# A change to a kernel

A Trainium2 kernel in Tile for eight cores. Each change is traced through the code before it is run; then its result is given, and at the end why.

## The reference

~~~python
import numpy as np
import jax
import jax.numpy as jnp
def _softmax(x, axis=-1):
    return jax.nn.softmax(x, axis=axis)
def _gelu(x):
    return jax.nn.gelu(x, approximate=True)
def _silu(x):
    return jax.nn.silu(x)
def _sigmoid(x):
    return jax.nn.sigmoid(x)
def _layernorm(x, axis=-1, eps=1e-05):
    m = jnp.mean(x, axis=axis, keepdims=True)
    v = jnp.var(x, axis=axis, keepdims=True)
    return (x - m) / jnp.sqrt(v + eps)
def _scatter_add(tgt, idx, src, axis=0):
    return tgt.at[idx].add(src)
def _segment_sum(src, seg, n):
    return jax.ops.segment_sum(src, seg, n)
kernel_name = 'mk_seq_postln_d1_jaxref_r4_e8eba2'
def setup_float32(seed: int=0):
    np.random.seed(seed)
    _w = jnp.asarray
    def _L0_attn_setup():
        import jax, jax.numpy as jnp
        import numpy as np
        B, N, D, BS = (2, 1024, 512, 64)
        def rms_norm(x):
            eps = jnp.asarray(jnp.finfo(x.dtype).eps, x.dtype)
            return x * jax.lax.rsqrt(jnp.mean(x * x, axis=-1, keepdims=True) + eps)
        def la_kernel(q, k, v, bs):
            b, n, d = q.shape
            T = n // bs
            qc = q.reshape(b, T, bs, d).transpose(1, 0, 2, 3)
            kc = k.reshape(b, T, bs, d).transpose(1, 0, 2, 3)
            vc = v.reshape(b, T, bs, d).transpose(1, 0, 2, 3)
            mask = jnp.tril(jnp.ones((bs, bs), q.dtype))
            def step(kv, qkv):
                qt, kt, vt = qkv
                s = jnp.einsum('bid,bjd->bij', qt, kt) * mask
                ot = jnp.einsum('bij,bjd->bid', s, vt) + jnp.einsum('bid,bde->bie', qt, kv)
                kv = kv + jnp.einsum('bjd,bje->bde', kt, vt)
                return (kv, ot)
            kv0 = jnp.zeros((b, d, d), q.dtype)
            _, o = jax.lax.scan(step, kv0, (qc, kc, vc))
            return o.transpose(1, 0, 2, 3).reshape(b, n, d)
        key = jax.random.key(0)
        ks = jax.random.split(key, 6)
        scale = 0.02
        x = jax.random.normal(ks[0], (B, N, D), jnp.float32)
        Wq = jax.random.normal(ks[1], (D, D), jnp.float32) * scale
        Wk = jax.random.normal(ks[2], (D, D), jnp.float32) * scale
        Wv = jax.random.normal(ks[3], (D, D), jnp.float32) * scale
        Wg = jax.random.normal(ks[4], (D, D), jnp.float32) * scale
        Wp = jax.random.normal(ks[5], (D, D), jnp.float32) * scale
        return {'x': x, 'Wq': Wq, 'Wk': Wk, 'Wv': Wv, 'Wg': Wg, 'Wp': Wp}
    _L0_attn_in = _L0_attn_setup()
    def _L0_ffn_setup():
        import jax, jax.numpy as jnp
        import numpy as np
        D_MODEL = 512
        D_EXPERT = 2048
        EPS = 1e-08
        def ternary_quant(w):
            scale = jnp.mean(jnp.abs(w)) + EPS
            q = jnp.clip(jnp.round(w / scale), -1.0, 1.0) * scale
            return w + jax.lax.stop_gradient(q - w)
        key = jax.random.key(0)
        k_x, k_up, k_gate, k_down = jax.random.split(key, 4)
        std_in = 1.0 / np.sqrt(D_MODEL)
        std_exp = 1.0 / np.sqrt(D_EXPERT)
        return {'x': jax.random.normal(k_x, (4, 512, D_MODEL), dtype=jnp.float32), 'W_up': jax.random.normal(k_up, (D_EXPERT, D_MODEL), dtype=jnp.float32) * std_in, 'W_gate': jax.random.normal(k_gate, (D_EXPERT, D_MODEL), dtype=jnp.float32) * std_in, 'W_down': jax.random.normal(k_down, (D_MODEL, D_EXPERT), dtype=jnp.float32) * std_exp}
    _L0_ffn_in = _L0_ffn_setup()
    _d = {'L0_attn_x': _L0_attn_in['x'], 'L0_attn_Wq': _L0_attn_in['Wq'], 'L0_attn_Wk': _L0_attn_in['Wk'], 'L0_attn_Wv': _L0_attn_in['Wv'], 'L0_attn_Wg': _L0_attn_in['Wg'], 'L0_attn_Wp': _L0_attn_in['Wp'], 'L0_ffn_W_up': _L0_ffn_in['W_up'], 'L0_ffn_W_gate': _L0_ffn_in['W_gate'], 'L0_ffn_W_down': _L0_ffn_in['W_down']}
    _x0 = _d['L0_attn_x']
    _d['L0_attn_x'] = jax.random.normal(jax.random.fold_in(jax.random.key(0), 1), (1, 4096, 512), dtype=_x0.dtype)
    del _x0
    return _d
def reference_float32(L0_attn_x, L0_attn_Wq, L0_attn_Wk, L0_attn_Wv, L0_attn_Wg, L0_attn_Wp, L0_ffn_W_up, L0_ffn_W_gate, L0_ffn_W_down):
    def _L0_attn_ref(x, Wq, Wk, Wv, Wg, Wp):
        import jax, jax.numpy as jnp
        import numpy as np
        B, N, D, BS = (2, 1024, 512, 64)
        def rms_norm(x):
            eps = jnp.asarray(jnp.finfo(x.dtype).eps, x.dtype)
            return x * jax.lax.rsqrt(jnp.mean(x * x, axis=-1, keepdims=True) + eps)
        def la_kernel(q, k, v, bs):
            b, n, d = q.shape
            T = n // bs
            qc = q.reshape(b, T, bs, d).transpose(1, 0, 2, 3)
            kc = k.reshape(b, T, bs, d).transpose(1, 0, 2, 3)
            vc = v.reshape(b, T, bs, d).transpose(1, 0, 2, 3)
            mask = jnp.tril(jnp.ones((bs, bs), q.dtype))
            def step(kv, qkv):
                qt, kt, vt = qkv
                s = jnp.einsum('bid,bjd->bij', qt, kt) * mask
                ot = jnp.einsum('bij,bjd->bid', s, vt) + jnp.einsum('bid,bde->bie', qt, kv)
                kv = kv + jnp.einsum('bjd,bje->bde', kt, vt)
                return (kv, ot)
            kv0 = jnp.zeros((b, d, d), q.dtype)
            _, o = jax.lax.scan(step, kv0, (qc, kc, vc))
            return o.transpose(1, 0, 2, 3).reshape(b, n, d)
        xn = rms_norm(x)
        q = jax.nn.silu(jnp.einsum('bnd,od->bno', xn, Wq))
        k = jax.nn.silu(jnp.einsum('bnd,od->bno', xn, Wk))
        v = jax.nn.silu(jnp.einsum('bnd,od->bno', xn, Wv))
        g = jax.nn.sigmoid(jnp.einsum('bnd,od->bno', xn, Wg))
        o = la_kernel(q, k, v, BS) * g
        return jnp.einsum('bnd,od->bno', o, Wp)
    def _L0_ffn_ref(x, W_up, W_gate, W_down):
        import jax, jax.numpy as jnp
        import numpy as np
        D_MODEL = 512
        D_EXPERT = 2048
        EPS = 1e-08
        def ternary_quant(w):
            scale = jnp.mean(jnp.abs(w)) + EPS
            q = jnp.clip(jnp.round(w / scale), -1.0, 1.0) * scale
            return w + jax.lax.stop_gradient(q - w)
        wu = ternary_quant(W_up)
        wg = ternary_quant(W_gate)
        wd = ternary_quant(W_down)
        up = jnp.einsum('bsd,ed->bse', x, wu)
        gate = jnp.einsum('bsd,ed->bse', x, wg)
        hidden = jax.nn.silu(up) * gate
        return jnp.einsum('bse,de->bsd', hidden, wd)
    x = L0_attn_x
    x = _layernorm(x + _L0_attn_ref(x, L0_attn_Wq, L0_attn_Wk, L0_attn_Wv, L0_attn_Wg, L0_attn_Wp), axis=-1)
    x = _layernorm(x + _L0_ffn_ref(x, L0_ffn_W_up, L0_ffn_W_gate, L0_ffn_W_down), axis=-1)
    return x
_drawn_inputs = setup_float32
def setup_float32(seed=0):
    import zlib
    import numpy as np
    out = dict(_drawn_inputs(seed))
    spreads = {}
    factors = {}
    for name, (base, spread) in spreads.items():
        noise = np.random.default_rng([zlib.crc32(name.encode()), seed]).standard_normal(out[name].shape)
        drawn = base * np.exp(spread * noise) if base else spread * noise
        out[name] = jnp.asarray(drawn.astype(out[name].dtype))
    for name, factor in factors.items():
        out[name] = (out[name] * factor).astype(out[name].dtype)
    return out
def setup_inputs():
    return {k: jnp.asarray(v).astype(jnp.bfloat16) for k, v in setup_float32(0).items()}
def reference(**inputs):
    out = reference_float32(**{k: v.astype(jnp.float32) for k, v in inputs.items()})
    return jax.tree.map(lambda v: v.astype(jnp.bfloat16), out)
~~~

## The kernel

This version passes the check below.

~~~python
from contextlib import ExitStack
import concourse.bass as bass
import concourse.tile as tile
from concourse import mybir
from concourse.libnrt import PhysicalAddress, get_dma_mask_from_physical, logical_to_physical_core_id
AF = mybir.ActivationFunctionType
ALU = mybir.AluOpType
AX = mybir.AxisListType
ET = mybir.EngineType
F32 = mybir.dt.float32
BF16 = mybir.dt.bfloat16
I32 = mybir.dt.int32
MESH = ("core_a", "core_b", "hbm")
GROUPS = [list(range(8))]
RMS_EPS = 1.1920928955078125e-07
LN_EPS = 1e-5
Q_EPS = 1e-8
MAGIC = float(0x5F3759DF)
def input_shard_spec():
    return {
        "L0_attn_x": (None, MESH, None),
        "L0_attn_Wg": (("core_a", "core_b"), "hbm"),
        "L0_attn_Wp": (("core_a", "core_b"), "hbm"),
        "L0_ffn_W_up": (MESH, None),
        "L0_ffn_W_gate": (MESH, None),
        "L0_ffn_W_down": (None, MESH),
    }
def kernel(tc, ins, outs):
    nc = tc.nc
    x_d = ins["L0_attn_x"]
    out_d = outs[0]
    P = 128
    H = 256
    with (
        tc.sbuf_pool(name="sb", bufs=1) as sb,
        tc.sbuf_pool(name="wk", bufs=2) as wk,
        tc.psum_pool(name="ptp", bufs=2) as ptp,
        tc.psum_pool(name="pmm", bufs=6) as pmm,
        tc.manual_schedule(engines={ET.PE, ET.Activation, ET.DVE, ET.SP, ET.Pool}),
        ExitStack() as stack,
    ):
        def S(shape, dt, name, tag=None):
            return sb.tile(shape, dt, name=name, tag=tag or name)
        def mm_tile():
            return pmm.tile([P, 512], F32, name="mm")
        def tp_tile():
            return ptp.tile([P, 1024], BF16, name="tp")
        xT = S([P, 4, 512], BF16, "xT")
        wT = {n: S([P, 4, 512], BF16, f"w{n}T") for n in "kvq"}
        gp_nat = S([P, 2, 256], BF16, "gp_nat")
        gp_loc = S([P, 2, 2, P], BF16, "gp_loc")
        ugT = S([P, 2, 4, 256], BF16, "ugT")
        dT = S([P, 2, 512], BF16, "dT")
        x_sb = S([P, 4, 512], BF16, "x_sb")
        xv = x_d[0].rearrange("(t p) d -> p t d", p=P)
        nc.sync.dma_start(out=x_sb[:, 0:2, :], in_=xv[:, 0:2, :])
        for c in (0, H):
            nc.sync.dma_start_transpose(out=wT["k"][:, :, c : c + H], in_=ins["L0_attn_Wk"][c : c + H, :])
        nc.sync.dma_start_transpose(out=xT[:, :, H:512], in_=x_d[0][H:512, :])
        nc.sync.dma_start_transpose(out=wT["v"][:], in_=ins["L0_attn_Wv"][:, :])
        nc.sync.dma_start(out=x_sb[:, 2:4, :], in_=xv[:, 2:4, :])
        nc.sync.dma_start_transpose(out=wT["q"][:], in_=ins["L0_attn_Wq"][:, :])
        nc.sync.dma_start_transpose(out=ugT[:, 0], in_=ins["L0_ffn_W_up"][:, :])
        nc.sync.dma_start_transpose(out=ugT[:, 1], in_=ins["L0_ffn_W_gate"][:, :])
        nc.sync.dma_start_transpose(out=dT[:], in_=ins["L0_ffn_W_down"][:, :])
        warm = S([P, 512], BF16, "warm")
        nc.vector.memset(warm[:], 0.0)
        tiny = S([P, 1], F32, "tiny")
        nc.vector.memset(tiny[:], 1.0)
        eps = S([P, 1], F32, "eps")
        nc.vector.memset(eps[:], LN_EPS)
        eps4 = S([P, 1], F32, "eps4")
        nc.vector.memset(eps4[:], 4.0 * LN_EPS)
        nc.scalar.activation(out=tiny[:], in_=tiny[:], func=AF.Silu)
        ident = S([P, P], BF16, "ident")
        nc.gpsimd.memset(ident[:], 1.0)
        nc.gpsimd.affine_select(out=ident[:], in_=ident[:], compare_op=ALU.is_equal, fill=0.0, base=0, pattern=[[1, P]], channel_multiplier=-1)
        ident2 = S([P, P], BF16, "ident2")
        nc.vector.tensor_scalar(out=ident2[:], in0=ident[:], scalar1=2.0, scalar2=None, op0=ALU.mult)
        ones = S([P, P], BF16, "ones")
        nc.vector.memset(ones[:], 1.0)
        c_red = S([P, 16], F32, "c_red")
        nc.vector.memset(c_red[:], 1.0 / (16.0 * 1048576.0))
        c_one = S([16, P], F32, "c_one")
        nc.vector.memset(c_one[:], 1.0)
        sc_loc = S([16, 4], F32, "sc_loc")
        nc.vector.memset(sc_loc[:], 0.0)
        cmask = S([P, 3 * P], BF16, "cmask")
        sc_all = S([16, 8, 4], F32, "sc_all")
        gp_all = [S([P, 8, 2, P], BF16, f"{n}_all") for n in "gp"]
        ug_loc = [S([P, 1024], BF16, f"ug_loc{i}") for i in range(2)]
        ug_all = [S([P, 8, 1024], BF16, f"ug_all{i}") for i in range(2)]
        dn_loc = S([P, 1024], BF16, "dn_loc")
        dn_all = S([P, 8, 1024], BF16, "dn_all")
        kv_loc = S([P, 2048], BF16, "kv_loc")
        kv_rcv = S([P, 2048], BF16, "kv_rcv")
        pf_loc = S([P, 2048], BF16, "pf_loc")
        pf_rcv = S([P, 2048], BF16, "pf_rcv")
        o_loc = [S([P, 512], BF16, f"o_loc{t}") for t in range(4)]
        o_rcv = [S([P, 7, 512], BF16, f"o_rcv{t}") for t in range(4)]
        nc.gpsimd.memset(cmask[:], 1.0)
        for b in (0, 2):
            nc.gpsimd.affine_select(out=cmask[:, b * P : (b + 1) * P], in_=cmask[:, b * P : (b + 1) * P], compare_op=ALU.is_ge, fill=0.0, base=0, pattern=[[1, P]], channel_multiplier=-1)
        nc.gpsimd.memset(pf_loc[:, 0:H], 0.0)
        def ln_mv(parts):
            mv = wk.tile([P, 2], F32, name="mv")
            st = wk.tile([P, len(parts), 6], F32, name="st", tag=f"st{len(parts)}")
            for j, z in enumerate(parts):
                nc.vector.bn_stats(out=st[:, j, :], in_=z)
            nc.vector.bn_aggr(out=mv[:], in_=st[:].rearrange("p a b -> p (a b)"))
            return mv
        def ln_rstd(mv, e):
            y = wk.tile([P, 1], F32, name="y")
            nc.scalar.activation(out=y[:], in_=mv[:, 1:2], func=AF.Abs_reciprocal_sqrt, bias=e[:])
            return y
        def ln_nmr(mv, y):
            nb = wk.tile([P, 1], F32, name="nb")
            nc.vector.scalar_tensor_tensor(out=nb[:], in0=mv[:, 0:1], scalar=-1.0, in1=y[:], op0=ALU.mult, op1=ALU.mult)
            return nb
        def ln_dve(out, z, mv, y):
            nc.vector.tensor_scalar(out=out, in0=z, scalar1=mv[:, 0:1], scalar2=y[:], op0=ALU.subtract, op1=ALU.mult)
        def ln_act(out, z, nb, y):
            nc.scalar.activation(out=out, in_=z, func=AF.Identity, scale=y[:], bias=nb[:])
        def tr4(dst_tile, srcs):
            for i, s in enumerate(srcs):
                nc.tensor.transpose(dst_tile[:, i * P : (i + 1) * P], s, ident[:])
        def evac(eng, out, in_):
            if eng == "a":
                nc.scalar.copy(out=out, in_=in_)
            else:
                nc.vector.tensor_copy(out=out, in_=in_)
        wps = mm_tile()
        def warm_up(n):
            for _ in range(n):
                nc.tensor.matmul(wps[:], lhsT=warm[:, 0:P], rhs=warm[:], start=True, stop=True)
        warm_up(5)
        ss = S([P, 4], F32, "ss")
        msq = S([P, 4], F32, "msq")
        rx = S([P, 4], F32, "rx")
        k_sb = S([P, 4, 512], BF16, "k_sb")
        v_sb = S([P, 4, 512], BF16, "v_sb")
        def x_sq(t):
            junk = wk.tile([P, 512], BF16, name="junk")
            nc.scalar.activation(out=junk[:], in_=x_sb[:, t, :], func=AF.Square, scale=512.0**-0.5, accum_out=ss[:, t : t + 1])
        def x_bn(t):
            st = wk.tile([P, 6], F32, name="st_x")
            mv = wk.tile([P, 2], F32, name="mv_x")
            nc.vector.bn_stats(out=st[:], in_=x_sb[:, t, :])
            nc.vector.bn_aggr(out=mv[:], in_=st[:])
            nc.vector.scalar_tensor_tensor(out=ss[:, t : t + 1], in0=mv[:, 0:1], scalar=mv[:, 0:1], in1=mv[:, 1:2], op0=ALU.mult, op1=ALU.add)
        def x_r(h):
            c = slice(2 * h, 2 * h + 2)
            w = wk.tile([P, 2], F32, name="rs_t")
            nc.vector.tensor_scalar(out=msq[:, c], in0=ss[:, c], scalar1=RMS_EPS, scalar2=None, op0=ALU.add)
            nc.vector.tensor_scalar(out=rx[:, c].bitcast(I32), in0=msq[:, c].bitcast(I32), scalar1=-0.5, scalar2=MAGIC, op0=ALU.mult, op1=ALU.add)
            for _ in range(2):
                nc.vector.tensor_tensor(out=w[:], in0=rx[:, c], in1=rx[:, c], op=ALU.mult)
                nc.vector.scalar_tensor_tensor(out=w[:], in0=w[:], scalar=-0.5, in1=msq[:, c], op0=ALU.mult, op1=ALU.mult)
                nc.vector.scalar_tensor_tensor(out=rx[:, c], in0=w[:], scalar=1.5, in1=rx[:, c], op0=ALU.add, op1=ALU.mult)
        def proj(nm, t):
            ps = mm_tile()
            for kd in range(4):
                nc.tensor.matmul(ps[:], lhsT=xT[:, kd, t * P : (t + 1) * P], rhs=wT[nm][:, kd, :], start=kd == 0, stop=kd == 3)
            return ps
        def silu(dst, t, ps):
            nc.scalar.activation(out=dst[:, t, :], in_=ps[:], func=AF.Silu, scale=rx[:, t : t + 1])
        def x_tr(t):
            tp = tp_tile()
            tr4(tp, [x_sb[:, t, kd * P : (kd + 1) * P] for kd in range(4)])
            nc.vector.tensor_copy(out=xT[:, :, t * P : (t + 1) * P], in_=tp[:, 0:512].rearrange("p (k n) -> p k n", k=4))
        x_sq(0)
        x_sq(1)
        x_tr(0)
        x_tr(1)
        kp = [mm_tile() for _ in range(4)]
        def k_proj(t, lo, hi):
            for kd in range(4):
                nc.tensor.matmul(kp[t][:, lo:hi], lhsT=xT[:, kd, t * P : (t + 1) * P], rhs=wT["k"][:, kd, lo:hi], start=kd == 0, stop=kd == 3)
        for c in (0, H):
            for t in (0, 1):
                k_proj(t, c, c + H)
        x_r(0)
        for t in (2, 3):
            k_proj(t, 0, 512)
        for t in (0, 1):
            silu(k_sb, t, kp[t])
        for i, n in enumerate("gp"):
            nc.scalar.dma_start(out=gp_nat[:, i, :], in_=ins[f"L0_attn_W{n}"][:, :])
        x_sq(2)
        x_bn(3)
        x_r(1)
        vp = [proj("v", 0), proj("v", 1)]
        for t in (0, 1):
            silu(v_sb, t, vp[t])
        for t in (2, 3):
            silu(k_sb, t, kp[t])
        kT = S([P, 4, 4, P], BF16, "kT", tag="wkT")
        nc.sync.dma_start_transpose(out=kT[:].rearrange("p t k n -> p (t k) n"), in_=k_sb[:].rearrange("p t d -> p (t d)"))
        dg = S([P, 512], BF16, "dg")
        rb = S([P, 512], BF16, "rb")
        xnT = S([P, 4, 512], BF16, "xnT")
        for t in range(4):
            nc.vector.tensor_scalar(out=dg[:, t * P : (t + 1) * P], in0=ident[:], scalar1=rx[:, t : t + 1], scalar2=None, op0=ALU.mult)
        vp += [proj("v", 2), proj("v", 3)]
        for t in (2, 3):
            silu(v_sb, t, vp[t])
        gtp = tp_tile()
        tr4(gtp, [gp_nat[:, i, k * P : (k + 1) * P] for i in range(2) for k in range(2)])
        rps = mm_tile()
        nc.tensor.matmul(rps[:], lhsT=ones[:], rhs=dg[:], start=True, stop=True)
        nc.vector.tensor_copy(out=rb[:], in_=rps[:])
        for kd in range(4):
            nc.vector.tensor_tensor(out=xnT[:, kd, :], in0=xT[:, kd, :], in1=rb[:], op=ALU.mult)
        kva = S([P, 2048], BF16, "kva")
        def kv_half(h):
            for kd in range(4):
                ps = mm_tile()
                for t in (2 * h, 2 * h + 1):
                    nc.tensor.matmul(ps[:], lhsT=k_sb[:, t, kd * P : (kd + 1) * P], rhs=v_sb[:, t, :], start=t == 2 * h, stop=t == 2 * h + 1)
                sl = slice(kd * 512, (kd + 1) * 512)
                if h == 0:
                    nc.scalar.copy(out=kva[:, sl], in_=ps[:])
                else:
                    nc.vector.tensor_tensor(out=kv_loc[:, sl], in0=ps[:], in1=kva[:, sl], op=ALU.add)
        ssw = S([P, 3], F32, "ssw")
        def abs_sum(i, w):
            nc.vector.tensor_reduce(out=ssw[:, i : i + 1], in_=w.rearrange("p a b -> p (a b)"), axis=AX.X, op=ALU.add, apply_absolute_value=True)
        nc.vector.tensor_copy(out=gp_loc[:].rearrange("p a k o -> p (a k o)"), in_=gtp[:, 0:512])
        cc = stack.enter_context(tc.collective(
            replica_groups=GROUPS,
            shared_outs=[sc_all[:], gp_all[0][:], gp_all[1][:], ug_all[0][:], ug_all[1][:], dn_all[:], kv_rcv[:], pf_rcv[:], *[o[:] for o in o_rcv]],
            sems=12,
        ))
        sem = list(cc.sems)
        def bcast(dst, src, s, **kw):
            inc = cc.remote_dma_broadcast_einops(dst, src, remote_sem=sem[s], **kw)
            cc.wait_inc(sem[s], inc, acquire=[dst])
        kv_half(0)
        kv_half(1)
        bcast(kv_rcv[:], kv_loc[:], 2, rearrange="R p (S f) -> S p (R f)", sizes={"S": 8})
        bcast(gp_all[0][:].rearrange("p r k o -> p r (k o)"), gp_loc[:, 0].rearrange("p k o -> p (k o)"), 0, repeat="R p f -> S p R f")
        for i, w in enumerate((ugT[:, 0], ugT[:, 1], dT[:])):
            abs_sum(i, w)
        def tern(eng, dst, src, i):
            pos = wk.tile([P, 4, P], BF16, name="pos", tag=f"pos{eng is nc.gpsimd}")
            neg = wk.tile([P, 4, P], BF16, name="neg", tag=f"neg{eng is nc.gpsimd}")
            eng.tensor_scalar(out=pos[:], in0=src, scalar1=thr[:, i : i + 1], scalar2=None, op0=ALU.is_gt)
            eng.tensor_scalar(out=neg[:], in0=src, scalar1=nthr[:, i : i + 1], scalar2=None, op0=ALU.is_lt)
            eng.tensor_tensor(out=dst, in0=pos[:], in1=neg[:], op=ALU.subtract)
        qT = S([P, 4, 512], BF16, "qT")
        tg = S([P, 4, 512], BF16, "tg")
        def proj_t(i, ot):
            ps = mm_tile()
            for kd in range(4):
                w = wT["q"][:, kd, ot * P : (ot + 1) * P] if i == 0 else gp_all[0][:, 2 * ot + kd // 2, kd % 2, :]
                nc.tensor.matmul(ps[:], lhsT=w, rhs=xnT[:, kd, :], start=kd == 0, stop=kd == 3)
            if i == 0:
                nc.scalar.activation(out=qT[:, ot, :], in_=ps[:], func=AF.Silu)
            else:
                nc.scalar.activation(out=tg[:, ot, :], in_=ps[:], func=AF.Tanh, scale=0.5)
        for ot in range(4):
            proj_t(0, ot)
        sps = [mm_tile(), mm_tile()]
        for kds in ((0, 1, 2), (3,)):
            for h in range(2):
                b = h * H
                for kd in kds:
                    nc.tensor.matmul(sps[h][:, 0:H], lhsT=kT[:, 2 * h, kd, :], rhs=qT[:, kd, b : b + H], start=kd == 0, stop=False)
                    nc.tensor.matmul(sps[h][:, H : H + P], lhsT=kT[:, 2 * h + 1, kd, :], rhs=qT[:, kd, b + P : b + H], start=False, stop=kd == 3)
        sh1 = S([P, 8, H], BF16, "sh1", tag="og0")
        sh2 = S([P, 8, H], BF16, "sh2", tag="wvT")
        kr = kv_rcv[:].rearrange("p (r f) -> p r f", r=8)
        pl = pf_loc[:].rearrange("p (r f) -> p r f", r=8)
        nc.vector.tensor_copy(out=sh1[:, 0], in_=kr[:, 0])
        nc.vector.tensor_tensor(out=sh1[:, 1:7], in0=kr[:, 1:7], in1=kr[:, 0:6], op=ALU.add)
        nc.vector.tensor_copy(out=pl[:, 1:3], in_=sh1[:, 0:2])
        scp = mm_tile()
        nc.tensor.matmul(scp[:16, 0:3], lhsT=c_red[:], rhs=ssw[:], start=True, stop=True)
        nc.vector.tensor_copy(out=sc_loc[:, 0:3], in_=scp[:16, 0:3])
        bcast(sc_all[:], sc_loc[:], 1, repeat="R p c -> S p R c")
        nc.vector.tensor_tensor(out=sh2[:, 2:7], in0=sh1[:, 2:7], in1=sh1[:, 0:5], op=ALU.add)
        nc.vector.tensor_copy(out=pl[:, 3:5], in_=sh2[:, 2:4])
        nc.vector.tensor_tensor(out=pl[:, 5:6], in0=sh2[:, 4:5], in1=kr[:, 0:1], op=ALU.add)
        nc.vector.tensor_tensor(out=pl[:, 6:7], in0=sh2[:, 5:6], in1=sh1[:, 1:2], op=ALU.add)
        nc.vector.tensor_tensor(out=pl[:, 7:8], in0=sh2[:, 6:7], in1=sh2[:, 2:3], op=ALU.add)
        bcast(pf_rcv[:], pf_loc[:], 3, rearrange="R p (S f) -> S p (R f)", sizes={"S": 8})
        bcast(gp_all[1][:].rearrange("p r k o -> p r (k o)"), gp_loc[:, 1].rearrange("p k o -> p (k o)"), 7, repeat="R p f -> S p R f")
        sT = []
        for h in range(2):
            s = S([P, 3 * P], BF16, f"sT{h}")
            nc.vector.tensor_tensor(out=s[:], in0=sps[h][:, 0 : 3 * P], in1=cmask[:], op=ALU.mult)
            sT.append(s)
        for ot in range(3):
            proj_t(1, ot)
        sbp = mm_tile()
        nc.tensor.matmul(sbp[:, 0:32], lhsT=c_one[:], rhs=sc_all[:].rearrange("p r c -> p (r c)"), start=True, stop=True)
        scl = S([P, 4], F32, "scl")
        thr = S([P, 4], F32, "thr")
        nthr = S([P, 4], F32, "nthr")
        sgd = S([P, 1], F32, "sgd")
        nc.vector.tensor_reduce(out=scl[:], in_=sbp[:, 0:32].rearrange("p (r c) -> p c r", c=4), axis=AX.X, op=ALU.add)
        nc.vector.tensor_scalar(out=scl[:], in0=scl[:], scalar1=Q_EPS, scalar2=None, op0=ALU.add)
        nc.vector.tensor_scalar(out=thr[:], in0=scl[:], scalar1=0.5, scalar2=None, op0=ALU.mult)
        nc.vector.tensor_scalar(out=nthr[:], in0=scl[:], scalar1=-0.5, scalar2=None, op0=ALU.mult)
        nc.vector.tensor_tensor(out=sgd[:], in0=scl[:, 1:2], in1=scl[:, 2:3], op=ALU.mult)
        def ug_tern(eng, et):
            for i in range(2):
                tern(eng, ug_loc[et][:, i * 512 : (i + 1) * 512].rearrange("p (k e) -> p k e", k=4), ugT[:, i, :, et * P : (et + 1) * P], i)
            bcast(ug_all[et][:], ug_loc[et][:], 4 + et, repeat="R p f -> S p R f")
        ug_tern(nc.vector, 0)
        ug_tern(nc.gpsimd, 1)
        proj_t(1, 3)
        nc.scalar.activation(out=tiny[:], in_=tiny[:], func=AF.Abs_reciprocal_sqrt)
        og = S([P, 4, 512], BF16, "og", tag="kv_loc")
        pf2 = S([P, 2048], BF16, "pf2")
        po = {}
        def pv(h, *prs):
            for pr in prs:
                ps = mm_tile()
                po[h, pr] = ps
                for e2 in range(2):
                    et = 2 * pr + e2
                    c = e2 * H
                    nc.tensor.matmul(ps[:, c : c + H], lhsT=v_sb[:, 2 * h, et * P : (et + 1) * P], rhs=sT[h][:, 0:H], start=e2 == 0, stop=False)
                    nc.tensor.matmul(ps[:, c + P : c + H], lhsT=v_sb[:, 2 * h + 1, et * P : (et + 1) * P], rhs=sT[h][:, H : H + P], start=False, stop=False)
        def inter(h, pr):
            st = (pf_rcv, pf2)[h]
            ps = po[h, pr]
            for e2 in range(2):
                et = 2 * pr + e2
                c = e2 * H
                for kd in range(4):
                    nc.tensor.matmul(ps[:, c : c + H], lhsT=st[:, kd * 512 + et * P : kd * 512 + (et + 1) * P], rhs=qT[:, kd, h * H : (h + 1) * H], start=False, stop=e2 == 1 and kd == 3)
        def gate(h, pr):
            nc.vector.scalar_tensor_tensor(
                out=og[:, 2 * pr : 2 * pr + 2, h * H : (h + 1) * H],
                in0=tg[:, 2 * pr : 2 * pr + 2, h * H : (h + 1) * H],
                scalar=1.0,
                in1=po[h, pr][:].rearrange("p (e n) -> p e n", e=2),
                op0=ALU.add,
                op1=ALU.mult,
            )
        x1 = S([P, 4, 512], BF16, "x1")
        x1T = S([P, 4, 512], BF16, "x1T")
        zp = [None] * 4
        def out_proj(t, *ets):
            if 0 in ets:
                zp[t] = mm_tile()
                if t == 1:
                    nc.tensor.matmul(zp[t][:], lhsT=ident2[:], rhs=x_sb[:, t, :], start=True, stop=False)
            for et in ets:
                nc.tensor.matmul(zp[t][:], lhsT=og[:, et, t * P : (t + 1) * P], rhs=gp_all[1][:, et // 2 :: 2, et % 2, :], start=t != 1 and et == 0, stop=et == 3)
        def resid(t):
            z = wk.tile([P, 512], F32, name="z")
            nc.vector.scalar_tensor_tensor(out=z[:], in0=x_sb[:, t, :], scalar=2.0, in1=zp[t][:], op0=ALU.mult, op1=ALU.add)
            return z
        def x1_tr(t, eng):
            tp = tp_tile()
            tr4(tp, [x1[:, t, kd * P : (kd + 1) * P] for kd in range(4)])
            evac(eng, x1T[:, :, t * P : (t + 1) * P], tp[:, 0:512].rearrange("p (k n) -> p k n", k=4))
        pv(0, 0, 1)
        for pr in range(2):
            inter(0, pr)
            gate(0, pr)
        nc.vector.tensor_tensor(out=pf2[:], in0=pf_rcv[:], in1=kva[:], op=ALU.add)
        pv(1, 0)
        out_proj(0, 0, 1, 2, 3)
        out_proj(1, 0, 1, 2, 3)
        z0 = resid(0)
        mv0 = ln_mv([z0[:]])
        y0 = ln_rstd(mv0, eps4)
        mv1 = ln_mv([zp[1][:]])
        nb0 = ln_nmr(mv0, y0)
        ln_act(x1[:, 0, :], z0[:], nb0, y0)
        y1 = ln_rstd(mv1, eps4)
        pv(1, 1)
        inter(1, 0)
        gate(1, 0)
        nb1 = ln_nmr(mv1, y1)
        ln_act(x1[:, 1, :], zp[1][:], nb1, y1)
        inter(1, 1)
        gate(1, 1)
        x1_tr(0, "a")
        out_proj(2, 0, 1)
        out_proj(3, 0, 1)
        x1_tr(1, "a")
        out_proj(2, 2, 3)
        out_proj(3, 2, 3)
        z2 = resid(2)
        z3 = resid(3)
        mv2 = ln_mv([z2[:]])
        y2 = ln_rstd(mv2, eps4)
        mv3 = ln_mv([z3[:]])
        y3 = ln_rstd(mv3, eps4)
        ln_dve(x1[:, 2, :], z2[:], mv2, y2)
        ln_dve(x1[:, 3, :], z3[:], mv3, y3)
        hT = [S([P, 4, 512], BF16, f"hT{i}", tag=n) for i, n in enumerate(("wkT", "wvT", "xT", "xnT"))]
        def up_gate(j, lo, hi):
            R, et = j % 8, j // 8
            n = hi - lo
            pu = mm_tile()
            if n <= H:
                pg, gu = pu[:, n : 2 * n], pu[:, 0:n]
            else:
                pg_ = mm_tile()
                pg, gu = pg_[:, 0:n], pu[:, 0:n]
            for i, ps in enumerate((gu, pg)):
                for kd in range(4):
                    off = (i * 4 + kd) * P
                    nc.tensor.matmul(ps, lhsT=ug_all[et][:, R, off : off + P], rhs=x1T[:, kd, lo:hi], start=kd == 0, stop=kd == 3)
            su = wk.tile([P, 512], BF16, name="su")
            nc.scalar.activation(out=su[:, 0:n], in_=gu, func=AF.Silu, scale=scl[:, 0:1])
            nc.vector.scalar_tensor_tensor(out=hT[j // 4][:, j % 4, lo:hi], in0=pg, scalar=sgd[:], in1=su[:, 0:n], op0=ALU.mult, op1=ALU.mult)
        NA = 8
        def a_blk(i, k, g):
            return hT[2 * (1 - k) + g][:, :, i * P : (i + 1) * P]
        def b_blk(k, n):
            c = (1 - k) * 512 + n * H
            return dn_all[:, :, c : c + H]
        A_SUM = [(7, (0, 1), (1, 1), ALU.subtract), (5, (0, 0), (0, 1), ALU.add), (1, (0, 0), (1, 1), ALU.add), (2, (1, 0), (1, 1), ALU.add), (6, (1, 0), (0, 0), ALU.subtract)]
        B_SUM = [(3, (0, 1), (1, 1), ALU.subtract), (4, (1, 0), (0, 0), ALU.subtract), (1, (0, 0), (1, 1), ALU.add), (7, (1, 0), (1, 1), ALU.add), (6, (0, 0), (0, 1), ALU.add)]
        sap = [S([P, 2, 8, P], BF16, f"sa{i}", tag=n) for i, n in enumerate(("k_sb", "x_sb", "pf_loc"))]
        sa = {r[0]: sap[i // 2][:, i % 2] for i, r in enumerate(A_SUM)}
        sbm = {r[0]: S([P, 8, H], BF16, f"sb{r[0]}", tag=n) for r, n in zip(B_SUM, ("qT", "tg", "v_sb", "kva", "pf2"))}
        def a_sum(i):
            m, p, q, op = A_SUM[i]
            for g in range(2):
                nc.vector.tensor_tensor(out=sa[m][:, 4 * g : 4 * g + 4], in0=a_blk(*p, g), in1=a_blk(*q, g), op=op)
        def b_sum(i):
            m, p, q, op = B_SUM[i]
            nc.vector.tensor_tensor(out=sbm[m][:], in0=b_blk(*p), in1=b_blk(*q), op=op)
        def st_a(m, k):
            if m in (3, 4):
                return a_blk(0 if m == 3 else 1, 0 if m == 3 else 1, k // 4)[:, k % 4, :]
            return sa[m][:, k]
        def st_b(m, k):
            if m in (2, 5):
                return b_blk(0 if m == 2 else 1, 0 if m == 2 else 1)[:, k, :]
            return sbm[m][:, k, :]
        for j in range(NA - 1):
            up_gate(j, 0, H)
        x1_tr(2, "d")
        x1_tr(3, "a")
        up_gate(NA - 1, 0, H)
        for et in range(2):
            tern(nc.vector, dn_loc[:, et * 512 : (et + 1) * 512].rearrange("p (k e) -> p k e", k=4), dT[:, et].rearrange("p (k e) -> p k e", k=4), 2)
        bcast(dn_all[:], dn_loc[:], 6, repeat="R p f -> S p R f")
        for j in range(NA, 16):
            up_gate(j, 0, 512)
            if 10 <= j < 15:
                b_sum(j - 10)
        for j in range(NA):
            up_gate(j, H, 512)
            if j < 5:
                a_sum(j)
        def down(ps, t, lo, hi, first):
            for n, j in enumerate(range(16)):
                R, et = j % 8, j // 8
                nc.tensor.matmul(ps, lhsT=hT[j // 4][:, j % 4, t * P : (t + 1) * P], rhs=dn_all[:, R, et * 512 + lo : et * 512 + hi], start=first and n == 0, stop=n == 15)
        nc.scalar.activation(out=tiny[:], in_=tiny[:], func=AF.Abs_reciprocal_sqrt)
        def strassen(m):
            ps = mm_tile()
            for k in range(8):
                nc.tensor.matmul(ps[:, 0:H], lhsT=st_a(m, k), rhs=st_b(m, k), start=k == 0, stop=k == 7)
            return ps[:, 0:H]
        ov = out_d[0].rearrange("(r t p) d -> t p r d", r=8, p=P)
        def send(t):
            s = sem[8 + t]
            for arm in tc.SwitchCoreId([ET.Pool, ET.SP], n=512):
                rank = arm.logical % 8
                phys = [logical_to_physical_core_id(arm.logical - rank + r, node_id_4=arm.node_id_4, trn_type="TRN2") for r in range(8)]
                masks = [get_dma_mask_from_physical(phys[r], phys[0]) for r in range(8)]
                if rank == 0:
                    nc.sync.dma_start(out=ov[t][:, 0, :], in_=o_loc[t][:])
                    cc.wait_inc(s, sum(m.bit_count() for m in masks[1:]), acquire=[o_rcv[t][:]])
                    nc.sync.dma_start(out=ov[t][:, 1:8, :], in_=o_rcv[t][:])
                else:
                    to = PhysicalAddress.from_phys(phys[0], node_id=arm.node_id_4)
                    cc.remote_dma(o_rcv[t][:, rank - 1, :], o_loc[t][:], remote_sem=s, pid=to.pnc, routing_id=to.rid, dma_engine_mask=masks[rank])
        za = wk.tile([P, 512], F32, name="z")
        zb = wk.tile([P, 512], F32, name="z")
        za1, za2, zb1, zb2 = za[:, 0:H], za[:, H:512], zb[:, 0:H], zb[:, H:512]
        def acc(out, a, b, op=ALU.add):
            nc.vector.tensor_tensor(out=out, in0=a, in1=b, op=op)
        def finish(t, z):
            mv = ln_mv([z])
            y = ln_rstd(mv, eps)
            ln_dve(o_loc[t][:], z, mv, y)
            send(t)
        m = strassen(3)
        acc(za2, x1[:, 0, H:512], m)
        acc(zb2, x1[:, 1, H:512], m)
        m = strassen(4)
        acc(za1, x1[:, 0, 0:H], m)
        acc(zb1, x1[:, 1, 0:H], m)
        m = strassen(5)
        acc(za1, za1, m, ALU.subtract)
        acc(za2, za2, m)
        m = strassen(1)
        acc(za1, za1, m)
        acc(zb2, zb2, m)
        m = strassen(7)
        acc(za1, za1, m)
        finish(0, za[:])
        m = strassen(2)
        acc(zb1, zb1, m)
        acc(zb2, zb2, m, ALU.subtract)
        m = strassen(6)
        acc(zb2, zb2, m)
        finish(1, zb[:])
        ps = mm_tile()
        down(ps[:], 2, 0, 512, True)
        z = wk.tile([P, 512], F32, name="z")
        acc(z[:], ps[:], x1[:, 2, :])
        finish(2, z[:])
        C = 384
        zc = wk.tile([P, C], F32, name="zc")
        ps = mm_tile()
        down(ps[:, 0:C], 3, 0, C, True)
        acc(zc[:], ps[:, 0:C], x1[:, 3, 0:C])
        ps = mm_tile()
        nc.tensor.matmul(ps[:, 0 : 512 - C], lhsT=ident[:], rhs=x1[:, 3, C:512], start=True, stop=False)
        down(ps[:, 0 : 512 - C], 3, C, 512, False)
        mv = ln_mv([zc[:], ps[:, 0 : 512 - C]])
        y = ln_rstd(mv, eps)
        nb = ln_nmr(mv, y)
        ln_act(o_loc[3][:, C:512], ps[:, 0 : 512 - C], nb, y)
        ln_dve(o_loc[3][:, 0:C], zc[:], mv, y)
        send(3)
~~~

## The check

Each version is built for the chip and then run in the instruction-level simulator with its race detector on. The run must end, and the outputs must be finite and agree with the reference within bounds. A version can fail by a data race, a semaphore race, a deadlock, NaN or inf, wrong values, a read of memory that it has not written, or a refusal by the build. The simulator fills memory that was never written with NaN and refuses most reads of bytes that still belong to an earlier tile. Tile gives a tile its slot at its first write; tiles of one tag take their slots in the order in which the code first writes them, while other ready work may be reordered; a deadlock over slots is found when the kernel is built.

## Change 1, to the kernel above

~~~diff
--- before.py
+++ after.py
@@ -48,7 +48,8 @@
         xT = S([P, 4, 512], BF16, "xT")
         wT = {n: S([P, 4, 512], BF16, f"w{n}T") for n in "kvq"}
         gp_nat = S([P, 2, 256], BF16, "gp_nat")
-        gp_loc = S([P, 2, 2, P], BF16, "gp_loc")
+        g_loc = S([P, 264], BF16, "g_loc")
+        p_loc = S([P, 256], BF16, "p_loc")
         ugT = S([P, 2, 4, 256], BF16, "ugT")
         dT = S([P, 2, 512], BF16, "dT")
         x_sb = S([P, 4, 512], BF16, "x_sb")
@@ -79,15 +80,11 @@
         nc.vector.tensor_scalar(out=ident2[:], in0=ident[:], scalar1=2.0, scalar2=None, op0=ALU.mult)
         ones = S([P, P], BF16, "ones")
         nc.vector.memset(ones[:], 1.0)
-        c_red = S([P, 16], F32, "c_red")
-        nc.vector.memset(c_red[:], 1.0 / (16.0 * 1048576.0))
-        c_one = S([16, P], F32, "c_one")
-        nc.vector.memset(c_one[:], 1.0)
-        sc_loc = S([16, 4], F32, "sc_loc")
-        nc.vector.memset(sc_loc[:], 0.0)
+        c_red = S([P, P], F32, "c_red")
+        nc.vector.memset(c_red[:], 1.0 / 1048576.0)
         cmask = S([P, 3 * P], BF16, "cmask")
-        sc_all = S([16, 8, 4], F32, "sc_all")
-        gp_all = [S([P, 8, 2, P], BF16, f"{n}_all") for n in "gp"]
+        g_all = S([P, 8, 264], BF16, "g_all")
+        p_all = S([P, 8, 2, P], BF16, "p_all")
         ug_loc = [S([P, 1024], BF16, f"ug_loc{i}") for i in range(2)]
         ug_all = [S([P, 8, 1024], BF16, f"ug_all{i}") for i in range(2)]
         dn_loc = S([P, 1024], BF16, "dn_loc")
@@ -166,8 +163,11 @@
             nc.scalar.activation(out=dst[:, t, :], in_=ps[:], func=AF.Silu, scale=rx[:, t : t + 1])
         def x_tr(t):
             tp = tp_tile()
-            tr4(tp, [x_sb[:, t, kd * P : (kd + 1) * P] for kd in range(4)])
-            nc.vector.tensor_copy(out=xT[:, :, t * P : (t + 1) * P], in_=tp[:, 0:512].rearrange("p (k n) -> p k n", k=4))
+            n = 2 if t == 0 else 4
+            for k in range(0, 4, n):
+                for i in range(k, k + n):
+                    nc.tensor.transpose(tp[:, i * P : (i + 1) * P], x_sb[:, t, i * P : (i + 1) * P], ident[:])
+                nc.vector.tensor_copy(out=xT[:, k : k + n, t * P : (t + 1) * P], in_=tp[:, k * P : (k + n) * P].rearrange("p (k n) -> p k n", k=n))
         x_sq(0)
         x_sq(1)
         x_tr(0)
@@ -222,14 +222,23 @@
                     nc.scalar.copy(out=kva[:, sl], in_=ps[:])
                 else:
                     nc.vector.tensor_tensor(out=kv_loc[:, sl], in0=ps[:], in1=kva[:, sl], op=ALU.add)
-        ssw = S([P, 3], F32, "ssw")
-        def abs_sum(i, w):
-            nc.vector.tensor_reduce(out=ssw[:, i : i + 1], in_=w.rearrange("p a b -> p (a b)"), axis=AX.X, op=ALU.add, apply_absolute_value=True)
-        nc.vector.tensor_copy(out=gp_loc[:].rearrange("p a k o -> p (a k o)"), in_=gtp[:, 0:512])
+        asum = S([P, 3], F32, "asum")
+        junk_w = S([P, 2, 1024], BF16, "junk_w", tag="pf2")
+        def abs_sum(i, w, on_act):
+            out = asum[:, i : i + 1]
+            w = w.rearrange("p a b -> p (a b)")
+            if on_act:
+                nc.scalar.activation(out=junk_w[:, i - 1], in_=w, func=AF.Abs, accum_out=out)
+            else:
+                nc.vector.tensor_reduce(out=out, in_=w, axis=AX.X, op=ALU.add, apply_absolute_value=True)
+        nc.vector.memset(g_loc[:, 262:264], 0.0)
+        nc.vector.tensor_copy(out=g_loc[:, 0:256], in_=gtp[:, 0:256])
+        nc.vector.tensor_copy(out=p_loc[:], in_=gtp[:, 256:512])
+        abs_sum(0, ugT[:, 0], False)
         cc = stack.enter_context(tc.collective(
             replica_groups=GROUPS,
-            shared_outs=[sc_all[:], gp_all[0][:], gp_all[1][:], ug_all[0][:], ug_all[1][:], dn_all[:], kv_rcv[:], pf_rcv[:], *[o[:] for o in o_rcv]],
-            sems=12,
+            shared_outs=[g_all[:], p_all[:], ug_all[0][:], ug_all[1][:], dn_all[:], kv_rcv[:], pf_rcv[:], *[o[:] for o in o_rcv]],
+            sems=10,
         ))
         sem = list(cc.sems)
         def bcast(dst, src, s, **kw):
@@ -237,10 +246,13 @@
             cc.wait_inc(sem[s], inc, acquire=[dst])
         kv_half(0)
         kv_half(1)
-        bcast(kv_rcv[:], kv_loc[:], 2, rearrange="R p (S f) -> S p (R f)", sizes={"S": 8})
-        bcast(gp_all[0][:].rearrange("p r k o -> p r (k o)"), gp_loc[:, 0].rearrange("p k o -> p (k o)"), 0, repeat="R p f -> S p R f")
-        for i, w in enumerate((ugT[:, 0], ugT[:, 1], dT[:])):
-            abs_sum(i, w)
+        abs_sum(1, ugT[:, 1], True)
+        abs_sum(2, dT[:], True)
+        bcast(kv_rcv[:], kv_loc[:], 1, rearrange="R p (S f) -> S p (R f)", sizes={"S": 8})
+        nc.vector.tensor_copy(out=g_loc[:, 256:259], in_=asum[:])
+        nc.vector.tensor_tensor(out=g_loc[:, 259:262], in0=asum[:], in1=g_loc[:, 256:259], op=ALU.subtract)
+        bcast(g_all[:], g_loc[:], 0, repeat="R p f -> S p R f")
+        p_inc = cc.remote_dma_broadcast_einops(p_all[:].rearrange("p r k o -> p r (k o)"), p_loc[:], remote_sem=sem[2], repeat="R p f -> S p R f")
         def tern(eng, dst, src, i):
             pos = wk.tile([P, 4, P], BF16, name="pos", tag=f"pos{eng is nc.gpsimd}")
             neg = wk.tile([P, 4, P], BF16, name="neg", tag=f"neg{eng is nc.gpsimd}")
@@ -252,7 +264,7 @@
         def proj_t(i, ot):
             ps = mm_tile()
             for kd in range(4):
-                w = wT["q"][:, kd, ot * P : (ot + 1) * P] if i == 0 else gp_all[0][:, 2 * ot + kd // 2, kd % 2, :]
+                w = wT["q"][:, kd, ot * P : (ot + 1) * P] if i == 0 else g_all[:, 2 * ot + kd // 2, (kd % 2) * P : (kd % 2 + 1) * P]
                 nc.tensor.matmul(ps[:], lhsT=w, rhs=xnT[:, kd, :], start=kd == 0, stop=kd == 3)
             if i == 0:
                 nc.scalar.activation(out=qT[:, ot, :], in_=ps[:], func=AF.Silu)
@@ -274,39 +286,36 @@
         nc.vector.tensor_copy(out=sh1[:, 0], in_=kr[:, 0])
         nc.vector.tensor_tensor(out=sh1[:, 1:7], in0=kr[:, 1:7], in1=kr[:, 0:6], op=ALU.add)
         nc.vector.tensor_copy(out=pl[:, 1:3], in_=sh1[:, 0:2])
-        scp = mm_tile()
-        nc.tensor.matmul(scp[:16, 0:3], lhsT=c_red[:], rhs=ssw[:], start=True, stop=True)
-        nc.vector.tensor_copy(out=sc_loc[:, 0:3], in_=scp[:16, 0:3])
-        bcast(sc_all[:], sc_loc[:], 1, repeat="R p c -> S p R c")
         nc.vector.tensor_tensor(out=sh2[:, 2:7], in0=sh1[:, 2:7], in1=sh1[:, 0:5], op=ALU.add)
         nc.vector.tensor_copy(out=pl[:, 3:5], in_=sh2[:, 2:4])
         nc.vector.tensor_tensor(out=pl[:, 5:6], in0=sh2[:, 4:5], in1=kr[:, 0:1], op=ALU.add)
         nc.vector.tensor_tensor(out=pl[:, 6:7], in0=sh2[:, 5:6], in1=sh1[:, 1:2], op=ALU.add)
         nc.vector.tensor_tensor(out=pl[:, 7:8], in0=sh2[:, 6:7], in1=sh2[:, 2:3], op=ALU.add)
-        bcast(pf_rcv[:], pf_loc[:], 3, rearrange="R p (S f) -> S p (R f)", sizes={"S": 8})
-        bcast(gp_all[1][:].rearrange("p r k o -> p r (k o)"), gp_loc[:, 1].rearrange("p k o -> p (k o)"), 7, repeat="R p f -> S p R f")
+        pf_inc = cc.remote_dma_broadcast_einops(pf_rcv[:], pf_loc[:], remote_sem=sem[2], rearrange="R p (S f) -> S p (R f)", sizes={"S": 8})
+        cc.wait_inc(sem[2], p_inc + pf_inc, acquire=[pf_rcv[:], p_all[:]])
         sT = []
         for h in range(2):
             s = S([P, 3 * P], BF16, f"sT{h}")
             nc.vector.tensor_tensor(out=s[:], in0=sps[h][:, 0 : 3 * P], in1=cmask[:], op=ALU.mult)
             sT.append(s)
+        ssw = S([P, 3], F32, "ssw")
+        nc.vector.tensor_reduce(out=ssw[:], in_=g_all[:, :, 256:262].rearrange("p r (h c) -> p c r h", c=3), axis=AX.XY, op=ALU.add)
         for ot in range(3):
             proj_t(1, ot)
         sbp = mm_tile()
-        nc.tensor.matmul(sbp[:, 0:32], lhsT=c_one[:], rhs=sc_all[:].rearrange("p r c -> p (r c)"), start=True, stop=True)
-        scl = S([P, 4], F32, "scl")
-        thr = S([P, 4], F32, "thr")
-        nthr = S([P, 4], F32, "nthr")
+        nc.tensor.matmul(sbp[:, 0:3], lhsT=c_red[:], rhs=ssw[:], start=True, stop=True)
+        scl = S([P, 3], F32, "scl")
+        thr = S([P, 3], F32, "thr")
+        nthr = S([P, 3], F32, "nthr")
         sgd = S([P, 1], F32, "sgd")
-        nc.vector.tensor_reduce(out=scl[:], in_=sbp[:, 0:32].rearrange("p (r c) -> p c r", c=4), axis=AX.X, op=ALU.add)
-        nc.vector.tensor_scalar(out=scl[:], in0=scl[:], scalar1=Q_EPS, scalar2=None, op0=ALU.add)
+        nc.vector.tensor_scalar(out=scl[:], in0=sbp[:, 0:3], scalar1=Q_EPS, scalar2=None, op0=ALU.add)
         nc.vector.tensor_scalar(out=thr[:], in0=scl[:], scalar1=0.5, scalar2=None, op0=ALU.mult)
         nc.vector.tensor_scalar(out=nthr[:], in0=scl[:], scalar1=-0.5, scalar2=None, op0=ALU.mult)
         nc.vector.tensor_tensor(out=sgd[:], in0=scl[:, 1:2], in1=scl[:, 2:3], op=ALU.mult)
         def ug_tern(eng, et):
             for i in range(2):
                 tern(eng, ug_loc[et][:, i * 512 : (i + 1) * 512].rearrange("p (k e) -> p k e", k=4), ugT[:, i, :, et * P : (et + 1) * P], i)
-            bcast(ug_all[et][:], ug_loc[et][:], 4 + et, repeat="R p f -> S p R f")
+            bcast(ug_all[et][:], ug_loc[et][:], 3 + et, repeat="R p f -> S p R f")
         ug_tern(nc.vector, 0)
         ug_tern(nc.gpsimd, 1)
         proj_t(1, 3)
@@ -349,7 +358,7 @@
                 if t == 1:
                     nc.tensor.matmul(zp[t][:], lhsT=ident2[:], rhs=x_sb[:, t, :], start=True, stop=False)
             for et in ets:
-                nc.tensor.matmul(zp[t][:], lhsT=og[:, et, t * P : (t + 1) * P], rhs=gp_all[1][:, et // 2 :: 2, et % 2, :], start=t != 1 and et == 0, stop=et == 3)
+                nc.tensor.matmul(zp[t][:], lhsT=og[:, et, t * P : (t + 1) * P], rhs=p_all[:, et // 2 :: 2, et % 2, :], start=t != 1 and et == 0, stop=et == 3)
         def resid(t):
             z = wk.tile([P, 512], F32, name="z")
             nc.vector.scalar_tensor_tensor(out=z[:], in0=x_sb[:, t, :], scalar=2.0, in1=zp[t][:], op0=ALU.mult, op1=ALU.add)
@@ -363,7 +372,7 @@
             inter(0, pr)
             gate(0, pr)
         nc.vector.tensor_tensor(out=pf2[:], in0=pf_rcv[:], in1=kva[:], op=ALU.add)
-        pv(1, 0)
+        pv(1, 0, 1)
         out_proj(0, 0, 1, 2, 3)
         out_proj(1, 0, 1, 2, 3)
         z0 = resid(0)
@@ -373,7 +382,6 @@
         nb0 = ln_nmr(mv0, y0)
         ln_act(x1[:, 0, :], z0[:], nb0, y0)
         y1 = ln_rstd(mv1, eps4)
-        pv(1, 1)
         inter(1, 0)
         gate(1, 0)
         nb1 = ln_nmr(mv1, y1)
@@ -444,7 +452,7 @@
         up_gate(NA - 1, 0, H)
         for et in range(2):
             tern(nc.vector, dn_loc[:, et * 512 : (et + 1) * 512].rearrange("p (k e) -> p k e", k=4), dT[:, et].rearrange("p (k e) -> p k e", k=4), 2)
-        bcast(dn_all[:], dn_loc[:], 6, repeat="R p f -> S p R f")
+        bcast(dn_all[:], dn_loc[:], 5, repeat="R p f -> S p R f")
         for j in range(NA, 16):
             up_gate(j, 0, 512)
             if 10 <= j < 15:
@@ -465,7 +473,7 @@
             return ps[:, 0:H]
         ov = out_d[0].rearrange("(r t p) d -> t p r d", r=8, p=P)
         def send(t):
-            s = sem[8 + t]
+            s = sem[6 + t]
             for arm in tc.SwitchCoreId([ET.Pool, ET.SP], n=512):
                 rank = arm.logical % 8
                 phys = [logical_to_physical_core_id(arm.logical - rank + r, node_id_4=arm.node_id_4, trn_type="TRN2") for r in range(8)]
~~~

### Trace

1. The diff, in order.
 - `gp_loc` becomes `g_loc` [P,264] and `p_loc` [P,256].
 - `c_red` grows to [P,P], constant 1/1048576. `c_one`, `sc_loc` and `sc_all` go. `gp_all` becomes `g_all` [P,8,264] and `p_all` [P,8,2,P].
 - `x_tr` splits tile 0 into two pairs of transposes, each followed by its own copy, in one `tp` bank.
 - `abs_sum` moves two of its three sums to ScalarE, with `junk_w` in tag `pf2`. The result goes to `asum`.
 - `g_loc` columns 256:264 are filled. `shared_outs` changes and `sems` goes from 12 to 10.
 - kv moves to semaphore 1, g stays on 0, and p and pf share 2 with one wait.
 - `scp` and the scalar broadcast go. `ssw` is now a reduction over `g_all`, and `sbp` is one matmul. `scl`, `thr` and `nthr` become [P,3].
 - ug uses 3 and 4, dn uses 5, `send` uses 6+t.
 - `pv(1, 1)` moves ahead of `out_proj(0, ...)`.

2. Names and sizes. `proj_t` reads `g_all`, `out_proj` reads `p_all`, and no line still names `gp_loc`, `gp_all`, `c_one` or `sc_all`. Bytes per partition: `c_red` 64 to 512, `c_one` minus 512, `g_all` plus 128, `sc_all` minus 128, `g_loc` plus 16. Growth is about nothing, and `junk_w` is 2*1024*2 = 4096 bytes, equal to `pf2`.

3. `x_tr(0)`: n=2, k=0 and k=2. k=0 transposes blocks 0 and 1 into tp[:, 0:256] and copies them to xT[:, 0:2, 0:128]. k=2 does blocks 2 and 3 into tp[:, 256:512] and copies to xT[:, 2:4, 0:128]. In the rearrange, k=2 and the pattern's own n resolves to 128. For t=1, n=4 gives one pass as before. Can TensorE write block 2 while VectorE reads blocks 0 and 1 in the same bank? The Trainium skill's PSUM page says such a pair collides in hardware, so an order is needed. Both accesses are of one tile, and Tile serializes same-bank accesses of two engines within a tensor. The k=2 transposes therefore wait for the first copy, which depends only on earlier transposes, so no cycle forms. The transposes overwrite rather than accumulate, and clearing status bits leaves the data of blocks 0 and 1. Closed.

4. `abs_sum`. `abs_sum(0, ugT[:, 0], False)` writes asum[:, 0:1] on VectorE. i=1 and i=2 run `AF.Abs` with `accum_out` and write junk_w[:, 0] and junk_w[:, 1]. ugT[:, 1] flattens 4*256 = 1024 and dT flattens 2*512 = 1024, matching. Is the accumulator output started fresh? `x_sq` uses the same form into the unwritten `ss`, and the rms values depend on it, so it overwrites. Operands are SBUF only. Does `junk_w` in the single slot of `pf2` block? Its two accesses are the two ScalarE writes. `pf2` is first written much later by the add of `pf_rcv` and `kva`, and the `sbm` tile of that tag later still. First-write order equals code order, and nothing that `pf2` feeds precedes the ScalarE writes. Closed.

5. `g_loc` coverage: 0:256 from `gtp`, 256:259 from `asum`, 259:262 the difference, 262:264 the memset. All 264 columns are written before the broadcast, so no NaN travels. The difference reads 256:259 and writes 259:262, disjoint. Its read of the just-written columns on VectorE needs a wait according to the Trainium skill's VectorE page; Tile emits that from the tracked dependency. `gtp` holds g blocks k=0,1 in 0:256 and p blocks in 256:512, so both copies take the right halves.

6. The scale value. `g_all[:, :, 256:262].rearrange("p r (h c) -> p c r h", c=3)`: column 256+3h+c, h=0 the rounded sum and h=1 the remainder. AX.XY sums r (8) and h (2), leaving [P,3] in fp32. The input is bf16 but the output fp32, so no low-precision accumulation. The two bf16 parts keep roughly 16 bits of each sum, so the threshold moves by parts in 1e5 or less, and few weights if any cross it. The matmul with `c_red` sums 128 partitions times 1/1048576. Each whole matrix has 2048*512 = 1048576 elements, spread over 8 cores, so the result is the mean, on all 128 output partitions. The old path divided by 16 because `c_one` summed 16 identical rows; both go together. `scl` is read at columns 0, 1, 2 and `thr` at i = 0, 1, 2, inside [P,3]. `sbp` is read by VectorE as its one PSUM input. Closed.

7. Indices into `g_all`: ot=0, kd=0 reads rank 0 columns 0:128; ot=1, kd=2 reads rank 3 columns 0:128; ot=3, kd=3 reads rank 7 columns 128:256. The former [k, o] layout flattened is the same. Starts are even byte addresses, legal for bf16.

8. Semaphores. Indices: g 0, kv 1, p and pf 2, ug 3 and 4, dn 5, send 6 to 9. With sems=10 all exist and none overlaps but 2. Can the wait on 2 be met early? The Trainium skill's DMA page warns that two DMAs in flight on one semaphore can fill each other's count when the wait is for a part. The only wait is `cc.wait_inc(sem[2], p_inc + pf_inc, acquire=[pf_rcv[:], p_all[:]])`, the full sum of both. A fast peer's pf increments may precede a slow peer's p increments, but the sum needs every one. No wait for `p_inc` alone exists. `p_all` is first read by `out_proj(0, ...)` and `pf_rcv` by `inter(0, 0)`, both after that acquire in code. Closed: the sum is reached only when both have landed.

9. Progress across cores. The sends go kv, g, p, pf. kv depends for its data on `kv_half` only. The g send needs `asum`, produced by VectorE and ScalarE from DMA-loaded weights, not from any received buffer. p needs `gtp`. pf needs `kv_rcv` through `sh1` and `sh2`, which all cores send before waiting on anything that pf supplies. `ssw` on VectorE stands after the pl sums and the sT products, and needs only g. The ug ternaries follow `scl`. No core waits on something its peer emits after waiting on it. `abs_sum(0)` ahead of `kv_half` delays VectorE for the ugT load, whose DMA stands ahead of the kT transpose on SP, so it is not held by it.

10. PSUM slots with 6 mm buffers. First-write order: q0 to q3, s0, s1, g0, g1, g2, sbp, g3, po00, po01, po10, po11, zp0, zp1, zp2, zp3. Each takes a free slot of the six: s0 and s1 end with the sT products; sbp ends with the add into `scl`, ahead of the ternaries; po00 and po01 end with `gate(0, *)`, which precede `out_proj(0, ...)`. Then `up_gate` finds a slot free, since `gate(1, 0)` has freed po10's by then. Does po11's early opening trap anything? Its `inter(1, 1)` and `gate(1, 1)` come before `zp2` and need only `pf2`, `qT` and `tg`. No cycle. Its group has its own bank, so `zp0` and `zp1` starts do not clear its bits.

11. Source reuse. `pf_loc`'s tag is reused by an `sa` pair written in the A sums, as before, and `p_loc` is never rewritten. So the p send left without its own wait exposes nothing on the sender.

12. Weighing. No fault stands. The riskiest new access is the read of `p_all` behind a semaphore shared with pf; the wait for `p_inc + pf_inc` with both buffers acquired closes it. Next is the same-bank transpose split, closed by Tile's bank tracking. What remains is doubt about how strictly the detector treats the shared semaphore. The forecast is a pass.

Verdict before the run: it passes the check (chance of passing: 86 in 100).

### Result

The version passed the check.

## Why change 1 passed

A near version produced NaN or inf:

~~~text
concourse.bass_interp.WorkerFailure: Worker process crashed during simulation: 2 (exit code 1), 4 (exit code 1), 5 (exit code 1), 7 (exit code 1)
Worker 2 raised bass_rust.NonfiniteError: g_loc_113 has 2 nan elements, 0.005918560606060606%
(The other workers' errors are in this exception's `raised`, and on stderr.)
~~~

From that version to this one:

~~~diff
--- before.py
+++ after.py
@@ -223,7 +223,8 @@
                 else:
                     nc.vector.tensor_tensor(out=kv_loc[:, sl], in0=ps[:], in1=kva[:, sl], op=ALU.add)
+        asum = S([P, 3], F32, "asum")
         junk_w = S([P, 2, 1024], BF16, "junk_w", tag="pf2")
         def abs_sum(i, w, on_act):
-            out = g_loc[:, 256 + 2 * i : 258 + 2 * i].bitcast(F32)
+            out = asum[:, i : i + 1]
             w = w.rearrange("p a b -> p (a b)")
             if on_act:
@@ -249,4 +250,6 @@
         abs_sum(2, dT[:], True)
         bcast(kv_rcv[:], kv_loc[:], 1, rearrange="R p (S f) -> S p (R f)", sizes={"S": 8})
+        nc.vector.tensor_copy(out=g_loc[:, 256:259], in_=asum[:])
+        nc.vector.tensor_tensor(out=g_loc[:, 259:262], in0=asum[:], in1=g_loc[:, 256:259], op=ALU.subtract)
         bcast(g_all[:], g_loc[:], 0, repeat="R p f -> S p R f")
         p_inc = cc.remote_dma_broadcast_einops(p_all[:].rearrange("p r k o -> p r (k o)"), p_loc[:], remote_sem=sem[2], repeat="R p f -> S p R f")
@@ -297,5 +300,5 @@
             sT.append(s)
         ssw = S([P, 3], F32, "ssw")
-        nc.vector.tensor_reduce(out=ssw[:], in_=g_all[:, :, 256:262].bitcast(F32).rearrange("p r c -> p c r"), axis=AX.X, op=ALU.add)
+        nc.vector.tensor_reduce(out=ssw[:], in_=g_all[:, :, 256:262].rearrange("p r (h c) -> p c r h", c=3), axis=AX.XY, op=ALU.add)
         for ot in range(3):
             proj_t(1, ot)
~~~

The place most easily broken is packing the three fp32 sums into `g_loc`, a BF16 tile that `bcast(g_all[:], g_loc[:], 0, ...)` sends.

The near version wrote each sum through `g_loc[:, 256 + 2 * i : 258 + 2 * i].bitcast(F32)`. Every column was written, but the low 16 bits of a finite fp32 value are arbitrary and, taken as bf16, can spell NaN. The message fits: `g_loc_113 has 2 nan elements`, and 2 of 128*264 = 33792 is the printed 0.0059 per cent. Likely the broadcast's BF16 read met them; the message does not name the instruction.

This version keeps the sums in `asum` and sends two genuine bf16 numbers: `nc.vector.tensor_copy(out=g_loc[:, 256:259], in_=asum[:])` and the remainder in 259:262. Both are finite, and the reduction over r and h adds them back in fp32.

The message's percentage, 2 of 33792 elements, shows that the simulator's finite check here counted the data as bf16 elements and not as the fp32 values packed in them. Whether a chip, moving those bytes unchanged and reading them as fp32, would be harmed is not run.

The shared semaphore holds too: each of the two broadcasts adds 16 at every receiver, 2 from each of the eight senders, and the one declared count is `p_inc + pf_inc`, 32, with both buffers in `acquire`.

The trace in hindsight. The forecast was right. The packing was only partly reasoned. Step 5 is false in its inference "All 264 columns are written before the broadcast, so no NaN travels": the near version also wrote all 264 (three fp32 values over 256:262, the memset over 262:264) and still held 2 NaN. What keeps NaN out is that 256:262 hold converted bf16 values, which step 6 describes as a rounded sum and a remainder but uses only for accuracy. Step 8 decided the semaphore: no wait for `p_inc` alone exists, so only the total of 32 releases the readers. The pass settles step 12's doubt about the detector on that shared slot. Step 10's first-write order recounts correctly.

To carry over. When fp32 values are packed into a bf16 tile to ride a broadcast, check whether each 16-bit half is a finite bf16 number, not only that every column is written; a bitcast low half can read as NaN in the simulator's check.
